# A change to a kernel

A Trainium2 kernel in raw Bass for eight cores. Each change is traced through the code before it is run; then its result is given, and at the end why.

## The inputs

From the reference program:

~~~python
kernel_name = 'mk_flamingo_gated_d1_seqx_r2_7ab65c'
~~~

The reference program's inputs, by name, type and shape, before any split over the cores:

~~~text
x: float32 [4, 1024, 512]
ctx_1024: float32 [4, 2048, 512]
mask_BxS2_ik0: int32 [4, 2048]
g_xattn: float32 [1]
g_ffn: float32 [1]
L0_xattn_Wq: float32 [512, 512]
L0_xattn_bq: float32 [512]
L0_xattn_Wk: float32 [512, 512]
L0_xattn_bk: float32 [512]
L0_xattn_Wv: float32 [512, 512]
L0_xattn_bv: float32 [512]
L0_ffn_m1: float32 [512, 64]
L0_ffn_m2: float32 [64, 32, 64]
L0_ffn_mb: float32 [32, 64]
L0_ffn_w1: float32 [512, 32, 64]
L0_ffn_w2: float32 [64, 32, 512]
L0_ffn_b2: float32 [512]
~~~

## The kernel

This version passes the check below. Parts that the changes do not touch are left out, as marked.

~~~python
from collections import namedtuple
from contextlib import ExitStack
from math import prod
import concourse.bass as bass
from concourse import mybir
F32 = mybir.dt.float32
F16 = mybir.dt.float16
I32 = mybir.dt.int32
ACT = mybir.ActivationFunctionType
ALU = mybir.AluOpType
AX_X = mybir.AxisListType.X
P = 128
B, SQ, SKV, D, H = 4, 1024, 2048, 512, 16
# ... lines 14 to 19 left out
DFF = D1 * D2
# ... lines 21 to 23 left out
N = 512
BANKS = 8
HG = P // W
GROUPS = H // HG
CC = SKV // N
JT = SKV // P
ST = N // P
# ... lines 31 to 33 left out
ITEMS = HG * ST * CC
assert N * CORES == B * SQ
# ... lines 36 to 43 left out
for _g in range(2, GROUPS):
    _next = [item for c in range(CC) for item in chunk_items(_g, c)]
    LATER += _next[:LEAD] + [("turn", _g - 1)] + _next[LEAD:]
LATER += [("turn", GROUPS - 1)]
# ... lines 48 to 58 left out
AT_W = {"k": 24576, "v": 32768, "q": 40960}
AT_SPILL, AT_PAIR_H, AT_PAIR_L = 49152, 57344, 65536
AT_OUT_H, AT_MASK, AT_ONES = 73728, 86016, 90112
AT_PROBS = {(0, 0): AT_STAGE[1], (0, 1): AT_W["k"], (1, 0): AT_W["v"], (1, 1): AT_PAIR_H}
AT_SUMS = (AT_PAIR_L, AT_OUT_H)
def norm_statistics(dve, n, moments, stats, small, step):
# ... lines 65 to 69 left out
    dve.tensor_tensor(gap, stats[:, :, 1], stats[:, :, 4], ALU.subtract)
    dve.tensor_tensor(tmp, stats[:, :, 2], stats[:, :, 5], ALU.add).then_inc(step, 1)
    dve.wait_ge(step, base + 2)
    dve.tensor_scalar(mean, total, 0.5, None, ALU.mult)
    dve.tensor_tensor(inv, gap, gap, ALU.mult)
    dve.tensor_scalar(rstd, tmp, 1.0 / D, EPS, ALU.mult, ALU.add).then_inc(step, 1)
    dve.wait_ge(step, base + 3)
    dve.scalar_tensor_tensor(var_eps, inv, 0.25, rstd, ALU.mult, ALU.add).then_inc(step, 1)
def norm_scale(dve, n, small, sqrt_done, step, unit=1.0):
# ... lines 79 to 83 left out
    dve.tensor_tensor(tmp, inv, inv, ALU.mult).then_inc(step, 1)
    dve.wait_ge(step, base + 6)
    dve.tensor_tensor(rstd, tmp, var_eps, ALU.mult).then_inc(step, 1)
    dve.wait_ge(step, base + 7)
    dve.tensor_scalar(tmp, rstd, -0.5 * unit, 1.5 * unit, ALU.mult, ALU.add).then_inc(step, 1)
    dve.wait_ge(step, base + 8)
    dve.tensor_tensor(rstd, inv, tmp, ALU.mult).then_inc(step, 1)
# ... lines 91 to 100 left out
def project(nc, ctx, arena, ident, banks, x, ctxT, mask, WqT, WkT, WvT, bq, bk, stacks, V, maxima, neg_max, shift, shift_loaded, w1, w2,
            w_spilled, spill_stored, g_attn, g_ffn, gate):
    K, Q = stacks
# ... lines 104 to 110 left out
    STEPS = [("K", 0, m) for m in range(GROUPS)] + [("T", 0, k) for k in range(KT)]
    STEPS += [("Q", 0, m) for m in range(GROUPS)] + [("V", 0, s) for s in range(ST)]
    for kind, c in (("K", 1), ("V", 1), ("K", 2), ("K", 3), ("V", 2), ("V", 3)):
        STEPS += [(kind, c, at) for at in range(ST)]
    assert GROUPS == ST and CC == 4
# ... lines 116 to 122 left out
    _first = number("K", 1, 1)
# ... lines 124 to 130 left out
    def sb(name, shape, dt):
        return ctx.enter_context(nc.sbuf_tensor(name, shape, dt))
    def sem(name):
        return ctx.enter_context(nc.semaphore("p_" + name))
    stage = [carve(arena, AT_STAGE[i], (KT, N), F32) for i in range(STAGES)]
    w_pair = {n: carve(arena, AT_W[n], (2, KT, D), F16) for n in "kvq"}
    w_h, w_l = ({n: w_pair[n][:, i] for n in "kvq"} for i in range(2))
    pair_h = carve(arena, AT_PAIR_H, (2, KT, N), F16)
    pair_l = carve(arena, AT_PAIR_L, (2, KT, N), F16)
    out_h = carve(arena, AT_OUT_H, (3, GROUPS, N), F16)
    out_l = V[:, 3 * ST:, :].rearrange("p j d -> p (j d)").bitcast(F16).rearrange("p (i g n) -> p i g n", i=2, g=GROUPS)
# ... lines 142 to 146 left out
    ones_h = carve(arena, AT_ONES, (N,), F16)[0:H * CC]
# ... lines 148 to 182 left out
    ROW_DMAS = 2 + GROUPS
# ... lines 184 to 209 left out
    def sync(sp):
        srcs = {"k": WkT, "v": WvT, "q": WqT}
        def load(name, halves=range(2)):
            n = load_of[name]
            for half in halves:
# ... lines 215 to 217 left out
                elif name[0] == "c":
                    c = int(name[1])
                    src = ctxT[half * HALF * P:(half + 1) * HALF * P, c * N:(c + 1) * N].rearrange(
# ... lines 221 to 224 left out
        def store(out, kind, c):
            sp.wait_ge(lo_done, LOS[number(kind, c, GROUPS - 1)] + 1)
            hi, lo = out_h[:, hi_buffer(kind, c)], out_l[:, lo_buffer(kind, c)[0]]
            low_at, high_at = (LO, (HI0, HI1)) if kind == "K" else (HI1, (HI0, LO))
            def rows(at, src, stored):
                for h in range(HG):
                    to = out[at:at + W, h, c] if kind == "K" else out[at:at + W, :, h, :]
# ... lines 232 to 246 left out
        for n, g in enumerate((g_attn, g_ffn)):
            sp.dma_start(gate[:, 0, n:n + 1], g.partition_broadcast(P)).then_inc(gates_loaded, 16)
        sp.wait_ge(bank_filled, number("T", 0, KT - 1) + 1)
        load("c1")
        store(K, "K", 0)
# ... lines 252 to 257 left out
        sp.dma_start(K[ONE_ROW:ONE_ROW + 1].rearrange("o h c g t -> o (h c g t)"), ones_h[:]).then_inc(rows_stored, 16)
        sp.dma_start(Q[MASK_ROW:MASK_ROW + 1].rearrange("o g h t -> o (g h t)"), ones_h[0:H, :]).then_inc(rows_stored, 16)
        sp.wait_ge(spread_ready, 1)
        for g in range(GROUPS):
            sp.dma_start(K[MASK_ROW:MASK_ROW + 1, :, :, g, :], mask_b[0:HG, :]).then_inc(rows_stored, 16)
        for c in range(1, CC):
            store(K, "K", c)
        sp.wait_ge(turn_left, 1)
        sp.dma_start(Q[ONE_ROW:ONE_ROW + 1, 0].rearrange("o h t -> o (h t)"), shift[:, 0, :]).then_inc(shift_loaded, 16)
    def gpsimd(pool):
# ... lines 268 to 273 left out
        def split_lo_of(name):
            for half in range(2):
                pool.wait_ge(split_hi, hi_number(name, half) + 1)
                pool.tensor_tensor(part(split_to(name, pair_l, w_l), half), part(source(name), half),
                                   part(split_to(name, pair_h, w_h), half), ALU.subtract
# ... lines 279 to 287 left out
        def spill_split(n):
            pool.wait_ge(spill_hi, n + 1)
            to = spill_out(n)
            pool.tensor_tensor(to[:, 1], spill_place(n), to[:, 0], ALU.subtract).then_inc(spill_lo, 1)
# ... lines 292 to 307 left out
    def scalar(act):
        def split(name, halves=range(2)):
            if name == "c1":
                act.wait_ge(bank_filled, number("Q", 0, GROUPS - 1) + 1)
            elif name == "c2":
                act.wait_ge(bank_filled, number("V", 0, ST - 1) + 1)
            elif name == "c3":
                act.wait_ge(bank_filled, number("V", 1, ST - 1) + 1)
            for half in halves:
                wait_loaded(act, name, half)
                act.activation(part(split_to(name, pair_h, w_h), half), part(source(name), half), ACT.Copy
                               ).then_inc(split_hi, 1)
        def leave(n):
            kind, c, at = STEPS[n]
            bank = bank_of(n)
            if kind == "K" and c >= 2 and at == 0:
                act.wait_ge(high_stored[f"K{c - 2}"], HIGHS)
            if kind == "K" and c >= 2:
                act.wait_ge(set_filled, 2 * (sets_of(c - 2)[-1] + 1))
            act.wait_ge(bank_filled, n + 1)
            if kind == "V":
# ... lines 329 to 333 left out
                act.activation(V[:, c * ST + at, :], bank, ACT.Copy).then_inc(values_out, 1)
                return
            if kind == "K":
                ins = act.activation(out_h[:, hi_buffer(kind, c), at, :], bank, ACT.Identity, bias=bk_f[:, at:at + 1])
            elif kind == "Q":
                if at == 0:
                    act.wait_ge(bias_ready, 1)
                ins = act.activation(out_h[:, hi_buffer(kind, c), at, :], bank, ACT.Identity, bias=bq_s[:, at:at + 1])
            else:
                ins = act.activation(pair_h[:, PAIR["x"], at, :], bank, ACT.Copy)
            ins.then_inc(hi_done, 1)
        def spill_hi_of(n):
            act.wait_ge(spill_loaded[n % SPILL_RING], 16 * (n // SPILL_RING + 1))
            if n >= OUT_RING:
                act.wait_ge(spill_stored[n % OUT_RING], 16 * (n // OUT_RING))
            act.activation(spill_out(n)[:, 0], spill_place(n), ACT.Copy).then_inc(spill_hi, 1)
        act.wait_ge(ident_ready, 1)
        act.activation(warm[:], ident[:, 0:1], ACT.Sqrt)
        for half in range(2):
# ... lines 353 to 362 stand in the diff
                split("c1")
            if (kind, c, at) == ("V", 0, ST - 1):
                split("c2")
            if (kind, c, at) == ("V", 1, ST - 1):
                split("c3")
            if (kind, c, at) == ("K", 2, 0):
                act.wait_ge(gates_loaded, 16 * 2)
                act.activation(gate[:, 1, :], gate[:, 0, :], ACT.Tanh)
            if n in SPILL_STEPS:
                spill_hi_of(SPILL_STEPS.index(n))
    def vector(dve):
        def weight_lo(name, halves=range(2)):
            for half in halves:
                dve.wait_ge(split_hi, hi_number(name, half) + 1)
                dve.tensor_tensor(part(split_to(name, pair_l, w_l), half), part(source(name), half),
                                  part(split_to(name, pair_h, w_h), half), ALU.subtract).then_inc(split_lo[name], 1)
        def leave(n):
# ... lines 380 to 383 left out
            if kind in "KQ" and at == 0:
                before = lo_buffer(kind, c)[1]
                if before is not None:
                    dve.wait_ge(before, LOWS)
            dve.wait_ge(hi_done, LOS[n] + 1)
            if kind == "T":
                ins = dve.tensor_tensor(pair_l[:, PAIR["x"], at, :], bank, pair_h[:, PAIR["x"], at, :], ALU.subtract)
            else:
                bias = bk_f if kind == "K" else bq_s
                ins = dve.scalar_tensor_tensor(out_l[:, lo_buffer(kind, c)[0], at, :], bank, bias[:, at:at + 1],
                                               out_h[:, hi_buffer(kind, c), at, :], ALU.add, ALU.subtract)
            ins.then_inc(lo_done, 1)
        def maximum(i, h):
# ... lines 397 to 400 left out
            dve.tensor_tensor_reduce(out=bank, in0=bank, in1=mask_b[:, c * N:(c + 1) * N], scale=1.0, scalar=LOWEST,
# ... lines 402 to 411 left out
        def norm_rows():
# ... lines 413 to 420 left out
            for s in range(ST):
                last = dve.tensor_scalar(rows[:, s, :], rows[:, s, :], moments[:, 2, s:s + 1], small[:, 4, s:s + 1],
                                         ALU.subtract, ALU.mult)
# ... lines 424 to 429 left out
        dve.tensor_scalar(bq_s[:], bq_f[:], SCALE, None, ALU.mult).then_inc(bias_ready, 1)
        for n, (kind, c, at) in enumerate(STEPS):
            if n > 0:
                leave(n - 1)
            if (kind, at) == ("Q", 1):
                dve.wait_ge(spread_loaded, 16)
                dve.tensor_scalar(mask_b[:], mask_spread, MASKED, -MASKED, ALU.mult, ALU.add).then_inc(spread_ready, 1)
# ... lines 437 to 446 left out
    def tensor(pe):
        def weight(name, cols):
            return lambda k: (w_h[name][:, k, cols], w_l[name][:, k, cols])
        def moving(name, cols=slice(0, N)):
            return lambda k: (pair_h[:, PAIR[name], k, cols], pair_l[:, PAIR[name], k, cols])
# ... lines 452 to 456 left out
        def step(n):
            kind, c, at = STEPS[n]
            bank = bank_of(n)
            cols = slice(at * P, (at + 1) * P)
            if kind == "T":
# ... lines 462 to 464 left out
                for s in range(ST):
                    last = pe.transpose(bank[:, s * P:(s + 1) * P], source("x")[:, s, cols], ident[:])
# ... lines 467 to 471 left out
            left, right = {"K": (weight("k", cols), moving(f"c{c}")),
                           "V": (moving(f"c{c}", cols), weight("v", slice(0, D)))}[kind]
            for k in range(KT):
                if kind == "K" and at == 0 and k % HALF == 0:
# ... lines 476 to 483 left out
        def queries():
            def products(w, lo, last):
                for m in range(GROUPS):
                    n = number("Q", 0, m)
                    cols = slice(m * P, (m + 1) * P)
                    if w is w_h and not lo:
                        pe.wait_ge(lo_done, LOS[number("K", 0, m)] + 1)
                    for k in range(KT):
# ... lines 492 to 494 left out
                        ins = pe.matmul(bank_of(n), w["q"][:, k, cols], x[:, PAIR["x"], k, :],
# ... lines 496 to 503 left out
        def first_keys():
            groups = [slice(m * P, (m + 1) * P) for m in range(GROUPS)]
            def products(w, pair, half, start=False):
                for m, cols in enumerate(groups):
                    for k in range(half * HALF, (half + 1) * HALF):
                        pe.matmul(banks[:, m, :], w["k"][:, k, cols], pair[:, PAIR["c0"], k, :],
# ... lines 510 to 518 left out
            for m, cols in enumerate(groups):
                pair_product(pe, banks[:, m, :], weight("k", cols), moving("c0"), range(HALF, KT), start=False
                             ).then_inc(bank_filled, 1)
        def maxima_set(i):
            c, g, s = SETS[i]
            pe.wait_ge(hi_done, LOS[number("K", c, g)] + 1)
# ... lines 525 to 528 left out
            for h in range(HG):
# ... lines 530 to 533 left out
                rows = slice(h * W, (h + 1) * W)
                last = pe.matmul(banks[:, RING + h, :], out_h[rows, hi_buffer("Q", 0), g, s * P:(s + 1) * P],
                                 out_h[rows, hi_buffer("K", c), g, :], start=True, stop=True)
# ... lines 537 to 548 left out
    return Stage(sync, gpsimd, scalar, vector, tensor, {
        "bank_filled": bank_filled, "steps": len(STEPS), "values_out": values_out, "set_free": set_free,
        "rows_stored": rows_stored, "rows": 16 * ROW_DMAS, "high_stored": high_stored, "highs": HIGHS,
        "low_stored": low_stored, "lows": LOWS, "c3_split": split_lo["c3"]})
def attend(nc, ctx, arena, before, ident, banks, x, bv, stacks, V, maxima, neg_max, shift, shift_loaded, w_spilled, spill_stored,
           x_f, heads, den, gate, w1_h, w1_l, w2_h, w2_l, m1, m2, mb, m1_f, m1_h, m1_l, m2_f, m2_1, m2_2, m1_ready, m2_ready, bias_ready):
    K, Q = stacks
    PAIRS = JT // 2
    UNITS = GROUPS * PAIRS
    QUADS = UNITS // 2
    QUADS_OF = PAIRS // 2
    SCORES = 2 * HG
    SCORE_RING, SLOT_RING, SUM_BANK, O_BANK, DEN_BANK = 3, 2, 5, 6, 7
    SLOT_BANK = SCORE_RING
    LAST_RING = SCORE_RING + 1
    LAST_SCORE = SCORES * PAIRS * (GROUPS - 1)
    assert LAST_SCORE % SCORE_RING == 0
    SPREAD = PAIRS * (GROUPS - 1) - 1
    EVEN = len(LATER) - 1
    items_of = [list(range(EVEN * u // SPREAD, EVEN * (u + 1) // SPREAD)) if u < SPREAD else [] for u in range(UNITS)]
# ... lines 569 to 571 left out
    ZERO_AT, HI_AT = UNITS - 7, UNITS - 4
# ... lines 573 to 577 left out
    def sums_before(quad):
        return 3 * quad - (quad == QUADS)
    def pool_heads(g):
        return HG - 1 if g < GROUPS - 1 else HG // 2
    def sum_banks(g):
        return banks[:, SUM_BANK + 1 - (HG - pool_heads(g)):SUM_BANK + 1, :]
    def sb(name, shape, dt):
        return ctx.enter_context(nc.sbuf_tensor(name, shape, dt))
    def sem(name):
        return ctx.enter_context(nc.semaphore("a_" + name))
    probs = {at: carve(arena, AT_PROBS[at], (HG, N), F32) for at in AT_PROBS}
    quad_sum = [carve(arena, at, (HG, N), F32) for at in AT_SUMS]
    selector = carve(arena, AT_ONES, (GROUPS, W), F32)
# ... lines 591 to 611 left out
    exp_done = sem("exp_done")
# ... lines 613 to 616 left out
    den_done = sem("den_done")
    den_copied = sem("den_copied")
    o_copied = sem("o_copied")
# ... lines 620 to 622 left out
    def sync(sp):
# ... lines 624 to 626 left out
        def load_weight(to, part, w, groups_done):
            if groups_done > 0:
                sp.wait_ge(exp_done, SCORES * PAIRS * groups_done)
            pieces, _, _, cols = w_spilled.shape
            to = to.rearrange("p k (m f) c -> p (k m) f c", f=cols // N)
            for f in range(cols // N):
                src = w_spilled[w * pieces // 2:(w + 1) * pieces // 2, :, part, f * N:(f + 1) * N]
                sp.dma_start(to[:, :, f, :], src.rearrange("n p c -> p n c")).then_inc(w_loaded, 16)
        sp.dma_start(mb_f[:], mb.rearrange("o (p c) -> (o p) c", p=P)).then_inc(mb_loaded, 16)
        sp.wait_ge(before["rows_stored"], before["rows"])
        sp.wait_ge(before["set_free"], HG * len(SETS))
        for name in ("Q0", "K3"):
            sp.wait_ge(before["high_stored"][name], before["highs"])
# ... lines 640 to 643 left out
        for at in (0, DL):
# ... lines 645 to 651 left out
        sp.wait_ge(exp_done, SCORES * PAIRS * (GROUPS - 1))
        for at in (0, DL):
# ... lines 654 to 656 left out
        for i, at in enumerate((BIAS_HI, BIAS_LO)):
# ... lines 658 to 661 left out
    def gpsimd(pool):
        pool.wait_ge(before["bank_filled"], before["steps"])
        pool.wait_ge(before["set_free"], HG * len(SETS))
        for name in ("K2", "K3"):
            pool.wait_ge(before["high_stored"][name], before["highs"])
        for quad in range(QUADS):
            total, own = quad_sum[quad % 2], pool_heads(quad // QUADS_OF)
            if quad >= 2:
                pool.wait_ge(den_done, quad - 1)
            pool.wait_ge(exp_done, SCORES * (2 * quad + 1))
            pool.tensor_tensor(total[:, 0:own], probs[0, 0][:, 0:own], probs[0, 1][:, 0:own], ALU.add
                               ).then_inc(pool_summed, 1)
            pool.wait_ge(exp_done, SCORES * (2 * quad + 1) + HG)
            pool.wait_ge(pool_summed, 3 * quad + 1)
            pool.tensor_tensor(total[:, 0:own], total[:, 0:own], probs[1, 0][:, 0:own], ALU.add
                               ).then_inc(pool_summed, 1)
            if quad < QUADS - 1:
                pool.wait_ge(exp_done, SCORES * (2 * quad + 2))
                pool.wait_ge(pool_summed, 3 * quad + 2)
                pool.tensor_tensor(total[:, 0:own], total[:, 0:own], probs[1, 1][:, 0:own], ALU.add
                                   ).then_inc(pool_summed, 1)
            if quad == RESIDUAL_AT[0] - 1:
                pool.wait_ge(bv_loaded, 16)
                pool.tensor_scalar(bv_f[:], bv_f[:], gate[:, 1, 0:1], None, ALU.mult).then_inc(bv_scaled, 1)
            if quad in RESIDUAL_AT:
                pool.wait_ge(x_loaded, 16)
                pool.wait_ge(bv_scaled, 1)
                rows = x_f[:, RESIDUAL_AT.index(quad), :]
                pool.tensor_tensor(rows, rows, bv_f[:], ALU.add)
            if quad == M1_AT[1]:
                pool.wait_ge(m1_hi, 1)
                pool.tensor_tensor(m1_l[:], m1_f[:], m1_h[:], ALU.subtract).then_inc(m1_ready, 1)
        pool.wait_ge(exp_done, SCORES * UNITS)
        pool.wait_ge(pool_summed, 3 * QUADS - 1)
        pool.wait_ge(m2_loaded, 16 * 2)
        pool.wait_ge(m2_hi, 1)
        rows = slice(DL, 2 * DL)
# ... lines 699 to 707 stand in the diff
            for q in range(SCORES):
                jj, h = divmod(q, HG)
                if h == 0 and u >= 2:
                    act.wait_ge(pv_done, 2 * (u - 2) + jj + 1)
                    act.wait_ge(pool_summed, 3 * (quad - 1) + (2 + jj if u % 2 else 1))
                    act.wait_ge(dve_summed, 2 * (u - 2) + jj + 1)
                act.wait_ge(scores_ready, SCORES * u + q + 1)
                act.activation(probs[u % 2, jj][:, h, :], banks[:, score_bank(SCORES * u + q), :], ACT.Exp
                               ).then_inc(exp_done, 1)
            if u == PAIRS:
                for stored in spill_stored:
                    act.wait_ge(stored, 16 * w_spilled.shape[0] // len(spill_stored))
            if u % PAIRS == 0 and u > 0:
                copy_o(u // PAIRS - 1)
            if u == 0:
                act.wait_ge(mb_loaded, 16)
                act.activation(mb_h[:, 0, :], mb_f[:], ACT.Copy).then_inc(mb_hi, 1)
            if u == M1_AT[0]:
                act.wait_ge(m1_loaded, 16 * 2)
                act.activation(m1_h[:], m1_f[:], ACT.Copy).then_inc(m1_hi, 1)
# ... lines 728 to 736 stand in the diff
            bank = banks[:, SLOT_BANK + n % SLOT_RING, :]
            dve.wait_ge(slot_filled, n + 1)
            if kind == "turn":
                dve.tensor_copy(shift[:, g, :], bank[0:HG * ST, 0:P]).then_inc(slot_free, 1)
                return
            _, _, c, h, s = LATER[n]
            column = item_column(h, s, c)
            dve.tensor_reduce(maxima[:, g, column:column + 1], bank, AX_X, ALU.max).then_inc(slot_free, 1)
            if LATER[n] == chunk_items(g, CC - 1)[-1]:
                dve.wait_ge(slot_free, n + 1)
                dve.tensor_reduce(neg_max[:, 0:HG * ST], maxima[:, g, :].rearrange("p (r c) -> p r c", c=CC),
                                  AX_X, ALU.max, negate=True).then_inc(neg_max_ready, 1)
        def add(u, jj):
            g, p = divmod(u, PAIRS)
            total, terms = sum_banks(g), probs[u % 2, jj][:, pool_heads(g):HG, :]
            dve.wait_ge(exp_done, SCORES * u + HG * (jj + 1))
# ... lines 753 to 759 left out
        def copy_sum(g):
            dve.wait_ge(dve_summed, 2 * PAIRS * (g + 1) - (g == GROUPS - 1))
            if g > 0:
                dve.wait_ge(den_done, QUADS_OF * g)
            dve.tensor_copy(quad_sum[g % 2][:, pool_heads(g):HG, :], sum_banks(g)).then_inc(sum_copied, 1)
        dve.wait_ge(before["rows_stored"], before["rows"])
        dve.memset(selector[:], 0.0).then_inc(zeros_ready, 1)
        dve.wait_ge(zeros_ready, 1)
        for g in range(GROUPS):
            dve.memset(selector[:, g, g:g + 1], 1.0).then_inc(selector_ready, 1)
        for u in range(UNITS):
# ... lines 771 to 780 left out
            if u == ZERO_AT:
                dve.wait_ge(exp_done, SCORES * PAIRS * (GROUPS - 1))
                dve.memset(m2_2[0:DL, :], 0.0).then_inc(m2_zeros, 1)
                dve.wait_ge(mb_hi, 1)
                dve.tensor_tensor(mb_h[:, 1, :], mb_f[:], mb_h[:, 0, :], ALU.subtract).then_inc(mb_lo, 1)
# ... lines 786 to 788 left out
        add(UNITS - 1, 0)
        copy_sum(GROUPS - 1)
    def tensor(pe):
        def stacked(name):
            pe.wait_ge(before["high_stored"][name], before["highs"])
            pe.wait_ge(before["low_stored"][name], before["lows"])
        def slot(n):
# ... lines 796 to 799 left out
            elif n == 0:
                pe.wait_ge(before["values_out"], JT)
                pe.wait_ge(before["set_free"], HG * (len(SETS) - 1) + 1)
# ... lines 803 to 808 left out
            pe.matmul(bank, Q[0:ONE_ROW, g, h, s * P:(s + 1) * P], K[0:ONE_ROW, h, c, g, :],
                      start=True, stop=True).then_inc(slot_filled, 1)
        def scores(u, q):
            g, p = divmod(u, PAIRS)
            jj, h = divmod(q, HG)
            j, n = 2 * p + jj, SCORES * u + q
            if n == 0:
                pe.wait_ge(before["rows_stored"], before["rows"])
                stacked("Q0")
            if g == 0 and q == 0 and j % ST == 0:
                stacked(f"K{j // ST}")
            if p == 0 and q == 0:
                pe.wait_ge(shift_loaded, 16 * (g + 1))
            if n < SCORE_RING:
                pe.wait_ge(before["values_out"], JT - ST + n + 1)
            if n >= LAST_SCORE + LAST_RING:
                pe.wait_ge(exp_done, n - LAST_RING + 1)
            elif n >= LAST_SCORE + SCORE_RING:
                pe.wait_ge(slot_free, len(LATER))
            elif n >= SCORE_RING:
                pe.wait_ge(exp_done, n - SCORE_RING + 1)
            pe.matmul(banks[:, score_bank(n), :], K[0:ROWS, h, j // ST, g, j % ST * P:(j % ST + 1) * P], Q[0:ROWS, g, h, :],
                      start=True, stop=True).then_inc(scores_ready, 1)
        def values(u, jj):
            g, p = divmod(u, PAIRS)
            pe.wait_ge(exp_done, SCORES * u + HG * (jj + 1))
            if u == 0 and jj == 0:
                pe.wait_ge(before["values_out"], JT)
                pe.wait_ge(before["set_free"], HG * len(SETS))
            if p == 0 and jj == 0 and g > 0:
                pe.wait_ge(o_copied, g)
            for h in range(HG):
                last = pe.matmul(banks[h * W:(h + 1) * W, O_BANK, :], V[:, 2 * p + jj, g * P + h * W:g * P + (h + 1) * W],
                                 probs[u % 2, jj][:, h, :], start=(p == 0 and jj == 0), stop=(p == PAIRS - 1 and jj == 1))
            last.then_inc(pv_done, 1)
        def sum_keys(g, terms, heads_of, start, stop):
            for h in heads_of:
                last = pe.matmul(banks[h * W:(h + 1) * W, DEN_BANK, :], selector[:, g, :], terms[:, h, :],
                                 start=start, stop=stop)
            return last
        def denominators(quad):
            g = quad // QUADS_OF
            if quad == 0:
                pe.wait_ge(selector_ready, GROUPS)
            pe.wait_ge(pool_summed, sums_before(quad + 1))
            last = sum_keys(g, quad_sum[quad % 2], range(pool_heads(g)), quad == 0, False)
            if quad % QUADS_OF == QUADS_OF - 1:
                pe.wait_ge(sum_copied, g + 1)
                last = sum_keys(g, quad_sum[g % 2], range(pool_heads(g), HG), g == 0, False)
            last.then_inc(den_done, 1)
        for u in range(UNITS):
            todo = items_of[u]
            for q in range(SCORES):
                scores(u, q)
                if u == SPREAD and q == TURN_AT:
                    slot(EVEN)
                elif u < SPREAD:
                    for n in todo[len(todo) * q // SCORES:len(todo) * (q + 1) // SCORES]:
                        slot(n)
                if q % HG == VALUES_AT and u > 0:
                    values(u - 1, q // HG)
            if u % 2 and u > 1:
# ... lines 871 to 878 stand in the diff
def ffn(nc, ctx, arena, before, ident, banks, stacks, V, x_f, heads, den, gate, m1_h, m1_l, m2_1, m2_2, m1_ready, m2_ready, bias_ready, b2,
        w1_h, w1_l, w2_h, w2_l, out):
    QT = DFF // N
    ITEMS = ST * QT
    GB = N // D2
    RT = N // P
    AT_XT, AT_LR, PREPS = 0, 1, 2
    PREP_BANK, Y_BANK = 7, 6
    MIDS, MID_BANK, BEHIND = 4, 2, 3
    TURN_BANK = MID_BANK
    TURNS, LAST = 4, ITEMS - 1
# ... lines 890 to 896 stand in the diff
        return ctx.enter_context(nc.semaphore("f_" + name))
    x1 = V[:, 2 * QT:2 * QT + ST, :]
    scale = sb("scale", [P, ST * H], F32)
    xn = V[:, 2 * QT + ST:2 * QT + 2 * ST, :]
    K, Q = stacks
    xT_h, xT_l = (K[:, i, :, GROUPS - 1, :] for i in range(2, 4))
    lr_h = carve(arena, AT_PROBS[0, 0], (N,), F16)
    lr_l = carve(arena, AT_PROBS[0, 0] + 1024, (N,), F16)
    peak = sb("peak", [P, 2, GB], F32)
    goes_on = carve(arena, AT_PROBS[0, 0] + 2048, (N,), F32)
    is_peak = carve(arena, AT_PROBS[0, 1], (2, N), F32)
    count = carve(arena, AT_PROBS[0, 1] + 4096, (2, N), F32)
    act_pair = carve(arena, AT_PROBS[1, 0], (2, 2, N), F16)
    act_f = carve(arena, AT_PROBS[1, 0] + 4096, (2, N), F32)
    aT = carve(arena, AT_PROBS[1, 1], (TURNS, 2 * RT, P), F16)
    result = carve(arena, AT_SUMS[0] + 4096, (2, D), F32)
    b2_f = carve(arena, AT_SUMS[0], (D,), F32)
    b2_g = carve(arena, AT_SUMS[0] + 2048, (D,), F32)
# ... lines 915 to 918 left out
    b2_loaded = sem("b2_loaded")
    zeros_ready = sem("zeros_ready")
    eps_ready = sem("eps_ready")
    b2_ready = sem("b2_ready")
# ... lines 923 to 926 left out
    prep_free = sem("prep_free")
    den_turned = sem("den_turned")
    inverted = sem("inverted")
    x1_done = sem("x1_done")
    ln_step = sem("f_ln_step")
    sqrt_done = sem("f_sqrt_done")
    biased = sem("biased")
    logits_filled = sem("logits_filled")
    mid_filled = sem("mid_filled")
    w2_done = sem("w2_done")
    peak_done = sem("peak_done")
    is_peak_done = sem("is_peak_done")
# ... lines 939 to 944 stand in the diff
    last_high = sem("last_high")
    last_low = sem("last_low")
    result_ready = sem("result_ready")
    result_stored = [sem(f"result_stored{i}") for i in range(2)]
    def part(tensor, half):
        return tensor[:, half * HALF:(half + 1) * HALF]
    def prep_number(s, kind):
        return PREPS * s + kind + 1
    def sync(sp):
        sp.wait_ge(before["den_done"], before["sums"] - 2)
        sp.dma_start(b2_f[:], b2.partition_broadcast(P)).then_inc(b2_loaded, 16)
        def store(s):
            sp.wait_ge(result_ready, s + 1)
            sp.dma_start(out[s * P:(s + 1) * P, :], result[:, s % 2, :]).then_inc(result_stored[s % 2], 16)
        for u in range(LAST):
            sp.wait_ge(low_done, u + 1)
            if u >= TURNS:
                sp.wait_ge(w2_done, u - TURNS + 1)
            sp.dma_start_transpose(aT[:, u % TURNS], act_pair[:, u % 2].rearrange("p i n -> p (i n)")).then_inc(turned[u % TURNS], 16)
            if u % QT == QT - 2 and u >= QT:
                store(u // QT - 1)
        store(ST - 1)
# ... lines 967 to 980 stand in the diff
            act.activation(small[:, 3, s:s + 1], small[:, 2, s:s + 1], ACT.Sqrt, bias=eps[:]).then_inc(sqrt_done, 1)
        def xT_hi(s):
            act.wait_ge(prep_filled, prep_number(s, AT_XT) + 1)
            act.activation(xT_h[:, :, s * P:(s + 1) * P], banks[:, PREP_BANK, :].rearrange("p (k t) -> p k t", t=P), ACT.Copy
                           ).then_inc(prep_hi, 1)
        def first_hi():
            for half in range(2):
                act.wait_ge(prep_filled, half + 1)
                act.activation(part(xT_h, half)[:, :, 0:P], banks[:, ROWS_BANK[half], 0:HALF * P].rearrange("p (k t) -> p k t", t=P),
                               ACT.Copy).then_inc(prep_hi, 1)
        def lr_hi(s):
            act.wait_ge(prep_filled, prep_number(s, AT_LR) + 1)
            act.activation(lr_h[:, s * P:(s + 1) * P], banks[:, PREP_BANK, 0:P], ACT.Copy).then_inc(prep_hi, 1)
        def high(u):
            act.wait_ge(act_done, u + 1)
# ... lines 996 to 1001 stand in the diff
            act.activation(aT[:, LAST % TURNS, 0:RT].rearrange("p f t -> p (f t)"), banks[:, TURN_BANK, :], ACT.Relu
                           ).then_inc(last_high, 1)
        act.wait_ge(eps_ready, 1)
        root(0)
        first_hi()
        lr_hi(0)
        for u in range(ITEMS):
            s, q = divmod(u, QT)
            if u < LAST:
                high(u)
            if u == 0:
                root(1)
# ... lines 1014 to 1024 left out
    def vector(dve):
        def preset():
            dve.wait_ge(before["pv_done"], before["values"] - 3)
            dve.wait_ge(before["pool_summed"], before["pool_sums"])
# ... lines 1029 to 1033 left out
        def denominators(tiles):
            dve.wait_ge(den_turned, tiles[-1] + 1)
            cols = slice(tiles[0] * H, (tiles[-1] + 1) * H)
            dve.reciprocal(scale[:, cols], banks[:, DEN_BANK[tiles[0]], cols]).then_inc(inverted, len(tiles))
        def scaled_heads(s):
            bank = banks[:, HEADS_BANK[s], :]
            dve.wait_ge(heads_turned, s + 1)
            dve.wait_ge(inverted, s + 1)
            dve.tensor_tensor(xn[:, s, :].rearrange("p (h w) -> p h w", w=W), bank.rearrange("p (h w) -> p h w", w=W),
                              scale[:, s * H:(s + 1) * H].unsqueeze(2).to_broadcast([P, H, W]), ALU.mult).then_inc(heads_left, 1)
        def residual(s):
            dve.wait_ge(heads_left, s + 1)
            dve.scalar_tensor_tensor(x1[:, s, :], xn[:, s, :], gate[:, 1, 0:1], x_f[:, s, :], ALU.mult, ALU.add).then_inc(x1_done, 1)
            dve.wait_ge(x1_done, s + 1)
            dve.bn_stats(stats[:, s, :], x1[:, s, :]).then_inc(ln_step, 1)
        def statistics(s):
# ... lines 1050 to 1052 left out
            dve.tensor_scalar(gap, even_mean, odd_mean, 0.5, ALU.subtract, ALU.mult)
            dve.tensor_scalar(moments[:, 2, s:s + 1], even_mean, odd_mean, 0.5, ALU.add, ALU.mult)
            dve.tensor_scalar(sq, even_sq, odd_sq, 1.0 / D, ALU.add, ALU.mult).then_inc(ln_step, 1)
            dve.wait_ge(ln_step, STEPS * s + 2)
            dve.scalar_tensor_tensor(var, gap, gap, sq, ALU.mult, ALU.add).then_inc(ln_step, 1)
            dve.wait_ge(ln_step, STEPS * s + 3)
            dve.tensor_scalar(var_eps, var, EPS, None, ALU.add).then_inc(ln_step, 1)
        def norm(s):
# ... lines 1061 to 1064 left out
            dve.scalar_tensor_tensor(tmp, inv, inv, var_eps, ALU.mult, ALU.mult).then_inc(ln_step, 1)
            dve.wait_ge(ln_step, STEPS * s + 6)
            dve.tensor_scalar(tmp, tmp, -0.5, 1.5, ALU.mult, ALU.add).then_inc(ln_step, 1)
            dve.wait_ge(ln_step, STEPS * s + 7)
            dve.tensor_tensor(rstd, inv, tmp, ALU.mult).then_inc(ln_step, 1)
            dve.wait_ge(ln_step, STEPS * s + 8)
            dve.tensor_scalar(xn[:, s, :], x1[:, s, :], moments[:, 2, s:s + 1], rstd, ALU.subtract, ALU.mult).then_inc(ln_step, 1)
        def xT_lo(s):
            dve.wait_ge(prep_hi, prep_number(s, AT_XT) + 1)
            dve.tensor_tensor(xT_l[:, :, s * P:(s + 1) * P], banks[:, PREP_BANK, :].rearrange("p (k t) -> p k t", t=P),
                              xT_h[:, :, s * P:(s + 1) * P], ALU.subtract).then_inc(prep_free, 1)
        def first_lo():
            for half in range(2):
                dve.wait_ge(prep_hi, half + 1)
                dve.tensor_tensor(part(xT_l, half)[:, :, 0:P], banks[:, ROWS_BANK[half], 0:HALF * P].rearrange("p (k t) -> p k t", t=P),
                                  part(xT_h, half)[:, :, 0:P], ALU.subtract).then_inc(prep_free, 1)
        def lr_lo(s):
            dve.wait_ge(prep_hi, prep_number(s, AT_LR) + 1)
# ... lines 1083 to 1092 stand in the diff
                                     aT[:, LAST % TURNS, 0:RT].rearrange("p f t -> p (f t)"), ALU.max, ALU.subtract
                                     ).then_inc(last_low, 1)
        def finish(u):
            if u < 0 or u % QT != QT - 1:
                return
            s = u // QT
            dve.wait_ge(w2_done, u + 1)
            dve.wait_ge(biased, s + 1)
            if s >= 2:
                dve.wait_ge(result_stored[s % 2], 16 * (s // 2))
            dve.scalar_tensor_tensor(result[:, s % 2, :], banks[:, Y_BANK, :], gate[:, 1, 1:2], x1[:, s, :],
                                     ALU.mult, ALU.add).then_inc(result_ready, 1)
        def mask(u):
            par = u % 2
            logits = banks[:, par, :].rearrange("p (g d) -> p g d", d=D2)
            dve.wait_ge(logits_filled, u + 1)
            dve.tensor_reduce(peak[:, par, :], logits, AX_X, ALU.max).then_inc(peak_done, 1)
            dve.wait_ge(peak_done, u + 1)
            dve.tensor_tensor(is_peak[:, par, :].rearrange("p (g d) -> p g d", d=D2), logits,
                              peak[:, par, :].unsqueeze(2).to_broadcast([P, GB, D2]), ALU.is_equal
                              ).then_inc(is_peak_done, 1)
            dve.wait_ge(is_peak_done, u + 1)
            dve.tensor_tensor_scan(count[:, par, :], goes_on[:], is_peak[:, par, :], 0.0, ALU.mult, ALU.add
                                   ).then_inc(count_done, 1)
# ... lines 1117 to 1122 stand in the diff
        denominators(range(1))
        scaled_heads(0)
        residual(0)
        statistics(0)
        norm(0)
        denominators(range(1, ST))
        first_lo()
        scaled_heads(1)
        dve.wait_ge(zeros_ready, 3)
        lr_lo(0)
        residual(1)
        mask(0)
        for u in range(ITEMS):
            s, q = divmod(u, QT)
            activations(u)
            if u == 0:
                statistics(1)
            if u == 2:
                lr_lo(1)
# ... lines 1142 to 1155 stand in the diff
                    scaled_heads(s + 1)
                    residual(s + 1)
                    statistics(s + 1)
                if q == 1:
                    norm(s + 1)
                if q == 2:
                    xT_lo(s + 1)
        low_last()
        for u in range(ITEMS - BEHIND, ITEMS):
            finish(u)
    def tensor(pe):
        bank = banks[:, PREP_BANK, :]
        def turn_den(s):
            pe.matmul(banks[:, DEN_BANK[s], s * H:(s + 1) * H], den[:, s * P:(s + 1) * P],
                      ident[:].rearrange("p (h w) -> p w h", w=W)[:, 0:GROUPS, :], start=True, stop=True
                      ).then_inc(den_turned, 1)
        def turn_heads(s):
            if s > 1:
                pe.wait_ge(prep_free, prep_number(s, 0))
            for g in range(GROUPS):
                last = pe.transpose(banks[:, HEADS_BANK[s], g * P:(g + 1) * P], heads[:, g, s * P:(s + 1) * P], ident[:])
# ... lines 1177 to 1187 left out
        def controller(s):
            rows = slice(s * P, (s + 1) * P)
# ... lines 1190 to 1195 left out
        def logits(u):
            s, q = divmod(u, QT)
            rows, cols = slice(s * P, (s + 1) * P), slice(q * N, (q + 1) * N)
# ... lines 1199 to 1203 left out
            pe.matmul(banks[:, u % 2, :], lr_l[:, rows], m2_2[:, cols], start=False, stop=True).then_inc(logits_filled, 1)
        def first(u, tiles=range(KT)):
            s, q = divmod(u, QT)
            rows = slice(s * P, (s + 1) * P)
            if u >= MIDS and tiles[0] == 0:
                pe.wait_ge(act_done, u - MIDS + 1)
            if u == HEADS_BANK[1] - MID_BANK:
                pe.wait_ge(heads_left, 2)
            pair_product(pe, banks[:, MID_BANK + u % MIDS, :], lambda k: (xT_h[:, k, rows], xT_l[:, k, rows]),
                         lambda k: (w1_h[:, k, q, :], w1_l[:, k, q, :]), tiles, start=(tiles[0] == 0), stop=(tiles[-1] == KT - 1)
                         ).then_inc(mid_filled, 1)
        def turn_last():
            pe.wait_ge(act_done, LAST + 1)
            for a in range(RT):
                last = pe.transpose(banks[:, TURN_BANK, a * P:(a + 1) * P], act_f[:, LAST % 2, a * P:(a + 1) * P], ident[:])
            last.then_inc(last_turned, 1)
        def second(u):
            if u < 0:
                return
            s, q = divmod(u, QT)
            if u == LAST:
                pe.wait_ge(last_low, 1)
            else:
                pe.wait_ge(turned[u % TURNS], 16 * (u // TURNS + 1))
            if q == 0 and s > 0:
                pe.wait_ge(result_ready, s)
            pair_product(pe, banks[:, Y_BANK, :], lambda a: (aT[:, u % TURNS, a, :], aT[:, u % TURNS, RT + a, :]),
# ... lines 1231 to 1239 stand in the diff
        for n in range(WARM_TURNS):
            pe.transpose(banks[:, Y_BANK, 0:P], ident[:], ident[:])
        turn_rows(0)
        for n in range(SPLIT_TURNS):
            pe.transpose(banks[:, Y_BANK, 0:P], ident[:], ident[:])
        pe.wait_ge(m1_ready, 1)
        controller(0)
        pe.wait_ge(before["w_loaded"], 16 * 8)
        first(0, range(HALF))
        pe.wait_ge(m2_ready, 2)
        pe.wait_ge(bias_ready, 16 * 2)
        logits(0)
        first(0, range(HALF, KT))
        for u in range(ITEMS):
            s, q = divmod(u, QT)
# ... lines 1255 to 1271 left out
        second(LAST - 2)
        turn_last()
        second(LAST - 1)
        second(LAST)
    return Stage(sync, gpsimd, scalar, vector, tensor, {})
def build(nc, x, ctxT, mask, g_attn, g_ffn, WqT, bq, WkT, bk, WvT, bv, m1, m2, mb, w1, w2, b2, out):
    with ExitStack() as ctx:
        def sb(name, shape, dt):
            return ctx.enter_context(nc.sbuf_tensor(name, shape, dt))
        ident = sb("ident", [P, P], F32)
        banks = ctx.enter_context(nc.psum_tensor("banks", [P, BANKS, N], F32))
        shift_loaded = ctx.enter_context(nc.semaphore("shift_loaded"))
        K = sb("K_stack", [P, HG, CC, GROUPS, N], F16)
        Q = sb("Q_stack", [P, GROUPS, HG, N], F16)
        V = sb("V", [P, JT, D], F32)
        maxima = sb("maxima", [P, GROUPS, ITEMS], F32)
        neg_max = sb("neg_max", [P, P], F32)
        shift = sb("shift", [HG * ST, GROUPS, P], F16)
        w_spilled = nc.dram_tensor("w_spilled", (2 * KT * 2, P, 2, DFF // 2), F16).ap()
        spill_stored = [ctx.enter_context(nc.semaphore(f"spill_stored{i}")) for i in range(4)]
        gate = sb("gate", [P, 2, 2], F32)
        arena = sb("arena", [P, ARENA // 2], F16)
        projected = project(nc, ctx, arena, ident, banks, x, ctxT, mask, WqT, WkT, WvT, bq, bk, (K, Q), V, maxima, neg_max, shift,
                            shift_loaded, w1, w2, w_spilled, spill_stored, g_attn, g_ffn, gate)
        x_f = carve(arena, AT_SPILL, (ST, D), F32)
        heads = carve(arena, AT_W["q"], (GROUPS, N), F32)
        den = carve(arena, AT_OUT_H + 8192, (N,), F32)
# ... lines 1299 to 1303 left out
        m2_1 = K[:, 0, :, GROUPS - 1, :]
        m1_ready, m2_ready, bias_ready = (ctx.enter_context(nc.semaphore(name)) for name in ("m1_ready", "m2_ready", "bias_ready"))
        w1_l = carve(arena, AT_STAGE[0], (KT, DFF // N, N), F16)
        w1_h, w2_h, w2_l = (K[:, :, :, g, :] for g in range(3))
        attended = attend(nc, ctx, arena, projected.sems, ident, banks, x, bv, (K, Q), V, maxima, neg_max, shift, shift_loaded,
                          w_spilled, spill_stored, x_f, heads, den, gate, w1_h, w1_l, w2_h, w2_l, m1, m2, mb, m1_f, m1_h, m1_l,
                          m2_f, m2_1, m2_2, m1_ready, m2_ready, bias_ready)
        fed = ffn(nc, ctx, arena, attended.sems, ident, banks, (K, Q), V, x_f, heads, den, gate, m1_h, m1_l, m2_1, m2_2,
                  m1_ready, m2_ready, bias_ready, b2, w1_h, w1_l, w2_h, w2_l, out)
# ... lines 1313 to 1338 left out
def kernel(x, ctx_1024, mask_BxS2_ik0, g_xattn, g_ffn, L0_xattn_Wq, L0_xattn_bq, L0_xattn_Wk, L0_xattn_bk,
# ... lines 1340 to 1362 left out
    rows = a(x).reshape(CORES, N, D)
    ctxT = a(ctx_1024).transpose(0, 2, 1)
    masks = a(mask_BxS2_ik0)[:, None, :].repeat(H, axis=1).reshape(B, H * CC, N)
    per_core = []
    for core in range(CORES):
# ... lines 1368 to 1372 left out
    out = nc.dram_tensor("out_x", (N, D), _mybir.dt.float32, kind="ExternalOutput").ap()
# ... lines 1374 to 1376 left out
~~~

## The check

Each version is built for the chip and then run in the instruction-level simulator with its race detector on. The run must end, and the outputs must be finite and agree with the reference within bounds. A version can fail by a data race, a semaphore race, a deadlock, NaN or inf, wrong values, a read of memory that it has not written, or a refusal by the build. The simulator fills memory that was never written with NaN and refuses most reads of bytes that still belong to an earlier tile.

## Change 1, to the kernel above

~~~diff
--- before.py
+++ after.py
@@ -353,10 +353,11 @@
             split("k", [half])
             split("c0", [half])
         norm_root(act, 0, small, sqrt_done, ln_step)
-        split("q")
         act.wait_ge(consts_loaded, 16 * 2)
         for n, (kind, c, at) in enumerate(STEPS):
             leave(n)
+            if (kind, c) == ("K", 0) and at < 2:
+                split("q", [at])
             if (kind, at) == ("T", KT - 1):
                 split("v")
             if (kind, at) == ("Q", GROUPS - 1):
@@ -699,9 +700,13 @@
         by_n = lambda t: t[rows, :].rearrange("p (q n) -> p q n", n=N)
         pool.tensor_tensor(m2_1[rows], by_n(m2_f), by_n(m2_2), ALU.subtract).then_inc(m2_ready, 1)
     def scalar(act):
-        def copy_o(g):
+        def copy_o(g, pieces=(slice(0, N),)):
             act.wait_ge(pv_done, 2 * PAIRS * (g + 1))
-            act.activation(heads[:, g, :], banks[:, O_BANK, :], ACT.Copy).then_inc(o_copied, 1)
+            for cols in pieces:
+                act.activation(heads[:, g, cols], banks[:, O_BANK, cols], ACT.Copy).then_inc(o_copied, 1)
+        def copy_den(cols):
+            act.wait_ge(den_done, QUADS + 1)
+            act.activation(den[:, cols], banks[:, DEN_BANK, cols], ACT.Copy).then_inc(den_copied, 1)
         act.wait_ge(before["c3_split"], 2)
         for u in range(UNITS):
             quad = u // 2
@@ -728,9 +733,9 @@
         act.wait_ge(m2_loaded, 16 * 2)
         act.activation(m2_1[0:DL], m2_f[0:DL, :].rearrange("p (q n) -> p q n", n=N), ACT.Copy).then_inc(m2_ready, 1)
         act.activation(warm[:], ident[:, 0:1], ACT.Sqrt)
-        copy_o(GROUPS - 1)
-        act.wait_ge(den_done, QUADS + 1)
-        act.activation(den[:], banks[:, DEN_BANK, :], ACT.Copy).then_inc(den_copied, 1)
+        copy_den(slice(0, P))
+        copy_o(GROUPS - 1, (slice(0, P), slice(P, N)))
+        copy_den(slice(P, N))
     def vector(dve):
         def slot(n):
             kind, g = LATER[n][:2]
@@ -871,8 +876,9 @@
                 denominators(u // 2 - 1)
         values(UNITS - 1, 0)
         denominators(QUADS - 1)
+        pe.wait_ge(exp_done, SCORES * UNITS)
+        sum_keys(GROUPS - 1, probs[1, 1], range(HG), False, True).then_inc(den_done, 1)
         values(UNITS - 1, 1)
-        sum_keys(GROUPS - 1, probs[1, 1], range(HG), False, True).then_inc(den_done, 1)
     return Stage(sync, gpsimd, scalar, vector, tensor, {
         "den_done": den_done, "sums": QUADS + 1, "den_copied": den_copied, "o_copied": o_copied, "w_loaded": w_loaded,
         "pv_done": pv_done, "values": 2 * UNITS, "pool_summed": pool_summed, "pool_sums": 3 * QUADS - 1, "sum_copied": sum_copied})
@@ -890,7 +896,7 @@
     DEN_BANK, WARM_TURNS, SPLIT_TURNS = [0] + [5] * (ST - 1), 32, 5
     ROWS_BANK = [PREP_BANK, 1]
     STEPS = 9
-    HEADS_BANK = [PREP_BANK, 4] + [PREP_BANK] * (ST - 2)
+    HEADS_BANK = [MID_BANK + 1, 4] + [PREP_BANK] * (ST - 2)
     def sb(name, shape, dt):
         return ctx.enter_context(nc.sbuf_tensor(name, shape, dt))
     def sem(name):
@@ -939,6 +945,7 @@
     count_done = sem("count_done")
     act_done = sem("act_done")
     high_done = sem("high_done")
+    relu_done = sem("relu_done")
     low_done = sem("low_done")
     turned = [sem(f"turned{i}") for i in range(TURNS)]
     last_turned = sem("last_turned")
@@ -967,14 +974,28 @@
         for k in range(2):
             sp.wait_ge(result_stored[k], 16 * ST // 2)
     def gpsimd(pool):
-        pool.wait_ge(m2_ready, 2)
-        pool.wait_ge(b2_loaded, 16)
-        pool.tensor_scalar(b2_g[:], b2_f[:], gate[:, 1, 1:2], None, ALU.mult).then_inc(b2_ready, 1)
-        pool.wait_ge(b2_ready, 1)
-        for s in range(ST):
+        def low(u):
+            pool.wait_ge(relu_done, u + 1)
+            if u > 0:
+                pool.wait_ge(low_done, u)
+            pool.tensor_tensor(act_pair[:, u % 2, 1], act_f[:, u % 2, :], act_pair[:, u % 2, 0], ALU.subtract).then_inc(low_done, 1)
+        def bias(s, lows):
+            pool.wait_ge(low_done, lows)
             pool.wait_ge(w2_done, QT * s + 1)
             pool.wait_ge(ln_step, STEPS * (s + 1))
             pool.tensor_tensor(x1[:, s, :], x1[:, s, :], b2_g[:], ALU.add).then_inc(biased, 1)
+            pool.wait_ge(biased, s + 1)
+        pool.wait_ge(m2_ready, 2)
+        for u in range(LAST):
+            low(u)
+            if u == 0:
+                pool.wait_ge(low_done, 1)
+                pool.wait_ge(b2_loaded, 16)
+                pool.tensor_scalar(b2_g[:], b2_f[:], gate[:, 1, 1:2], None, ALU.mult).then_inc(b2_ready, 1)
+                pool.wait_ge(b2_ready, 1)
+            if u > 0 and u % QT == 0:
+                bias(u // QT - 1, u + 1)
+        bias(ST - 1, LAST)
     def scalar(act):
         def root(s):
             act.wait_ge(ln_step, STEPS * s + 3)
@@ -996,6 +1017,8 @@
             if u >= 2:
                 act.wait_ge(turned[(u - 2) % TURNS], 16 * ((u - 2) // TURNS + 1))
             act.activation(act_pair[:, u % 2, 0], act_f[:, u % 2, :], ACT.Relu).then_inc(high_done, 1)
+            act.wait_ge(high_done, u + 1)
+            act.activation(act_f[:, u % 2, :], act_f[:, u % 2, :], ACT.Relu).then_inc(relu_done, 1)
         def high_last():
             act.wait_ge(last_turned, 1)
             act.wait_ge(w2_done, LAST - TURNS + 1)
@@ -1083,10 +1106,6 @@
             rows = slice(DL, 2 * DL)
             dve.tensor_tensor(lr_l[rows, s * P:(s + 1) * P], banks[rows, PREP_BANK, 0:P], lr_h[rows, s * P:(s + 1) * P],
                               ALU.subtract).then_inc(prep_free, 1)
-        def low(u):
-            dve.wait_ge(high_done, u + 1)
-            dve.scalar_tensor_tensor(act_pair[:, u % 2, 1], act_f[:, u % 2, :], 0.0, act_pair[:, u % 2, 0],
-                                     ALU.max, ALU.subtract).then_inc(low_done, 1)
         def low_last():
             dve.wait_ge(last_high, 1)
             dve.scalar_tensor_tensor(aT[:, LAST % TURNS, RT:].rearrange("p f t -> p (f t)"), banks[:, TURN_BANK, :], 0.0,
@@ -1117,6 +1136,8 @@
         def activations(u):
             dve.wait_ge(mid_filled, u + 2)
             dve.wait_ge(count_done, u + 1)
+            if u >= 2:
+                dve.wait_ge(low_done, u - 1)
             dve.scalar_tensor_tensor(act_f[:, u % 2, :], count[:, u % 2, :], 1.0, banks[:, MID_BANK + u % MIDS, :],
                                      ALU.is_equal, ALU.mult).then_inc(act_done, 1)
         preset()
@@ -1142,14 +1163,11 @@
             if q == 3 and 0 < s < ST - 1:
                 lr_lo(s + 1)
             if u == 0:
-                low(u)
                 norm(1)
             if u + 1 < ITEMS:
                 mask(u + 1)
             if u == 0:
                 xT_lo(1)
-            if 0 < u < LAST:
-                low(u)
             finish(u - BEHIND)
             if 0 < s < ST - 1:
                 if q == 0:
@@ -1231,9 +1249,11 @@
                          lambda a: (w2_h[:, q, a, :], w2_l[:, q, a, :]), range(RT),
                          start=(q == 0), stop=(q == QT - 1)).then_inc(w2_done, 1)
         pe.wait_ge(before["den_copied"], 1)
+        turn_den(0)
         pe.wait_ge(before["o_copied"], GROUPS)
-        turn_den(0)
         turn_heads(0)
+        pe.wait_ge(before["o_copied"], GROUPS + 1)
+        pe.wait_ge(before["den_copied"], 2)
         for s in range(1, ST):
             turn_den(s)
         turn_heads(1)
~~~

### Trace

1. Hunks in order.
- Projection ACT: `split("q")` moves from before the step loop to halves 0 and 1 after `leave(0)` and `leave(1)` (stage, `w_h["q"]`, `split_hi`).
- `copy_o` gains pieces and `copy_den` is new (bank 6, bank 7, `heads`, `den`, `o_copied`, `den_copied`).
- The ACT tail is now den 0:128, heads 0:128, heads 128:512, den 128:512.
- PE: the last `sum_keys` goes ahead of `values(UNITS - 1, 1)`.
- `HEADS_BANK[0]` goes from 7 to 3. `relu_done` is new.
- Pool takes over `low(u)`; `b2_g` and the bias adds are interleaved with it.
- ACT `high` adds an in-place Relu of `act_f`.
- DVE loses `low` and its calls; `activations` waits on `low_done`.
- PE head of ffn: `turn_den(0)` comes earlier, with two new waits.

2. Split of q. `hi_number` must match the order of increments on `split_hi`. The order was k0, c0_0, k1, c0_1, q0, q1, then v at T3. STEPS begins with four K0 steps, so q0 and q1 now follow `leave(0)` and `leave(1)`, still before v. The numbers hold.

3. Can this deadlock? ACT now waits on `bank_filled` 1 and 2 before it splits q. Those come from `first_keys`, which uses the k and c0 pairs only. Their highs still precede the loop. Any DVE work that feeds `norm_root(act, 0, ...)` could not wait on q before either, since q already stood after `norm_root`. `leave(0)` for K c=0 waits on no buffer. The place of q's low split in the DVE and Pool streams is among the lines left out. A cycle would need q's low split ahead of a k or c0 low split; nothing printed shows that. q is first used in `queries`, after all K0 steps.

4. Attend tail on PE. GROUPS=4, HG=4, PAIRS=8, UNITS=32, QUADS=16. `denominators(15)` makes `den_done` 16 and the moved sum makes it 17. It reads `probs[1, 1]` of u=31, guarded by `pe.wait_ge(exp_done, SCORES * UNITS)` = 256. The value order on bank 7 is unchanged, start False. `values(31, 1)` then writes bank 6. The ffn sync wait is `sums - 2` = 15, still quad 14, the last user of `quad_sum[0]`.

5. ACT tail. `copy_den(0:128)` waits for 17, so PE has finished bank 7. PE is then on bank 6 while ACT reads bank 7, so no collision. `copy_o(3, ...)` waits `pv_done` 64 and increments `o_copied` to 4 and 5. `den_copied` reaches 1, then 2. ScalarE is strict FIFO and is the only incrementer, so 4 always means heads 0:128.

6. ffn head on PE. `turn_den(0)` waits `den_copied` 1, reads `den[:, 0:P]` and writes bank 0. Are bank 0 score reads over? `den_done` 17 followed `exp_done` 256, so yes. `turn_heads(0)` waits `o_copied` 4, reads columns 0:128 of every group and writes bank 3. Bank 3's score reads are over by the same count, and PE's score stream earlier waited `slot_free` for all LATER. ACT may be reading bank 6 or 7 meanwhile, not bank 3. `wait_ge(o_copied, GROUPS + 1)` and `wait_ge(den_copied, 2)` then precede the other turns, the warm transposes into bank 6 and every use of bank 7.

7. Bank 3 is also MID for u=1 (2 + 1 % 4). `first` guards only u=2, with `heads_left` 2. Could `first(1)` overwrite bank 3 before `scaled_heads(0)` reads it? `first(1)` uses `xT_h`, and the first turned rows come from `xn` after `norm(0)`. `norm(0)` follows `residual(0)`, which waits `heads_left` 1. `controller(0)` and `first(0)` need those turned rows, and `first(1)` follows them on PE. The dependency chain closes it. The DVE reads bank 3 while PE is on banks 4, 5 and 6: no collision. DVE's `inverted` for s=0 reads bank 0, which `logits(0)` touches only after the same chain.

8. Pool `low`. The operands are `act_f` fp32 and `act_pair` fp16, all SBUF; Pool already does such subtractions. u=0: DVE makes `act_done` 1, ACT writes the high half (`high_done` 1), waits for it, runs Relu over `act_f` in place (`relu_done` 1), and Pool subtracts (`low_done` 1). The result equals max(a, 0) − high, as before. sync's transpose waits `low_done` 1, which carries the ACT write too.

9. Buffer reuse, with QT=4 and ITEMS=16. At u=2 ACT waits `turned[0]` 16 before rewriting pair 0. Pool's write of the low half follows through `relu_done` 3. `activations(2)` waits `low_done` 1, so `act_f[0]` is free of ACT and Pool. u=7 waits 6, meaning low(5). u=15 waits 14, meaning low(13); low goes up to u=14, giving 15. `turn_last` transposes `act_f[1]`, written by `activations(15)` and untouched by in-place Relu; the Relu is in `high_last` and `low_last`.

10. The removed DVE low carried a wait on `high_done`. Was `count` protected by it? `activations(u-1)` reads `count[par]` and the scan in `mask(u+1)` rewrites it. Between them DVE waits `peak_done` and `is_peak_done`, raised by later DVE instructions in a strict FIFO queue. The order holds without low. `act_f` has its new explicit wait.

11. Pool bias and cycles. bias(0) runs after low(4) with `low_done` 5, and waits `w2_done` 1 and `ln_step` 9. While Pool is held, DVE may still run `activations(6)` (needs 5). second(0) needs only transpose 0. In PE's loop second trails by about three items (`second(LAST - 2)` stands after the loop), with `first` ahead needing `act_done` of u-3. So it does not need item 7. DVE's finish(3) at u=6 waits `biased` 1, which needs low(4) only. bias(1) after low(8) needs `w2_done` 5; second(4) needs `result_ready` 1 from finish(3) at DVE trip 6. bias(2) after low(12) needs 9; finish(7) is at trip 10, needing bias(1), already done. bias(3) waits 15 lows and `w2_done` 13. finish(15) comes at the end. `ln_step` 18, 27 and 36 come from norms at trips 0, 5 and 9, before the Pool points 8, 12 and the end. No cycle appears. The exact PE loop lines are left out.

12. b2 and x1. `b2_g` is computed after low(0) and `b2_loaded`, and waited on through `b2_ready` before any bias. `x1[:, s]` is read by norm before `ln_step` 9(s+1) and by finish after `biased`. The Trainium skill's GPSIMD page warns that consecutive Pool instructions are no barrier between cores; the added waits on `low_done`, `b2_ready` and `biased` cover this. `act_f` at +4096 is 4096 bytes, inside the 8192-byte slot.

13. Forecast: no fault is found. The riskiest new access is `turn_heads(0)` into bank 3 with the later `first(1)`, closed by `dve.wait_ge(heads_left, s + 1)` in `residual` ahead of `norm(0)`. For the Pool path, `dve.wait_ge(low_done, u - 1)` closes reuse. What remains is the left-out q low split placement and the PE loop. The change should pass.

Verdict before the run: it passes the check (chance of passing: 82 in 100).

### Result

The version passed the check. It also gave the right result on a Trainium2 chip.

## Why change 1 passed

A near version failed with a data race:

~~~text
PsumBankConflict: PSUM bank conflict (core 0): PE WRITE(banks) and the earlier Activation READ(banks) both use PSUM bank 7, partitions 0-31, and nothing orders them: the earlier instruction is Activation instruction #340 and engine PE is only synchronized with Activation instructions through #338.
Prior Instruction I-1493 : ACT Activation wait:S[a_den_done]>=17 out=[dt.float32@arena_set+20608:[[22784, 128], [1, 384]]] in=[dt.float32@banks_set+3712:[[4096, 128], [1, 384]], 0, 1, 0] func=ActivationFunctionType.Copy  update:S[a_den_copied]++1
[cut]
~~~

From that version to this one:

~~~diff
--- before.py
+++ after.py
@@ -897,5 +897,5 @@
     ROWS_BANK = [PREP_BANK, 1]
     STEPS = 9
-    HEADS_BANK = [PREP_BANK, 4] + [PREP_BANK] * (ST - 2)
+    HEADS_BANK = [MID_BANK + 1, 4] + [PREP_BANK] * (ST - 2)
     def sb(name, shape, dt):
         return ctx.enter_context(nc.sbuf_tensor(name, shape, dt))
~~~

The tightest place is the start of `ffn` on PE. `turn_heads(0)` runs after only `den_copied` 1 and `o_copied` 4. At that point ACT may still have two copies to do: heads columns 128:512 from bank 6 and `copy_den(slice(P, N))` from bank 7. `HEADS_BANK[0] = MID_BANK + 1 = 3` puts the early transposes in neither bank. `turn_den(0)`, which runs before them, writes bank 0. The turns after `turn_heads(0)` and the warm transposes come after `pe.wait_ge(before["den_copied"], 2)`.

The near version differs only in that entry: `PREP_BANK`, bank 7. Its message names a PE write and the Activation read at `banks_set+3712`, which is 7·512 + 128, 384 columns wide, updating `a_den_copied`. That is the second denominator copy. It is #340, while PE is synchronized through #338, which fits the first heads piece that raises `o_copied` to 4. The `den_copied` 2 wait stands too late for a bank 7 `turn_heads(0)`.

The deciding rule is in the PSUM skill page and the message: two engines on one bank and quadrant need an order, even at other columns. Later reuse of bank 3 by `first(1)` is ordered through `heads_left`, `norm(0)` and the turned rows. The chip run was right for this version; the near version on a chip is not run.

The trace in hindsight. The forecast was right. Step 6 decided it: it noted that ACT "may be reading bank 6 or 7 meanwhile, not bank 3", exactly what the near version violates. Step 13 named bank 3 as the riskiest access but paired it with `first(1)`, not with ACT's pending read.

Step 11's phrase that `biased` 1 "needs low(4) only" holds for the lows alone: `bias(0, 5)` waits `low_done` 5, and also `w2_done` 1 and `ln_step` 9, as the start of that step says.

Step 3 left q's low-split placement open, and step 11's "trails by about three items" rested on left-out PE loop lines. The pass settles that neither deadlocks.

To carry over. When a drain copy is split so that another engine can start after the first piece, check that its early PSUM writes avoid every bank which the remaining pieces still read, whichever columns they use.
